# A change to a kernel

A Trainium2 kernel in raw Bass. Each change is traced through the code before it is run; then its result is given, and at the end why.

## The kernel

This version passes the check below. Parts that the changes do not touch are left out, as marked.

~~~python
import concourse.bass as bass
from concourse import mybir
from contextlib import ExitStack
def attention_and_ffn_block(
    nc: bass.Bass,
    x: bass.AP,
    wq: bass.AP,
    wk: bass.AP,
    wv: bass.AP,
    wo: bass.AP,
    su_in: bass.AP,
    su_mid: bass.AP,
# ... lines 13 to 21 left out
):
# ... lines 23 to 28 left out
    P = 128
    BATCH, T, C = x.shape
    NH, NKV, D = 32, 8, 64
    HALF = D // 2
    REP = NH // NKV
    CT = C // P
    TT = T // P
    F = w_down.shape[0]
    FT = F // P
    STEPS = NKV * TT
    EPS = 1e-5
    MASKED = -3.0e38
    KV_PER_TILE = P // HALF
    SIDES = NKV // KV_PER_TILE
    ROPE_JOBS = [("k", 0), ("q", 0), ("q", 1), ("q", 2), ("q", 3), ("q", 4), ("k", 1), ("q", 5), ("q", 6), ("q", 7)]
    JOBS = len(ROPE_JOBS)
    K_STACKED = 4 * 16
    Q_STACKED = REP * 2 * 16
    def job(kind, n):
# ... lines 48 to 69 stand in the diff
    HIDDEN_AFTER = {0: [0, 1], 1: [2, 3], 2: [4, 5], 3: [6, 7]}
    USES = [("x", 0, 0, 0), ("x", 0, 0, 1), ("k", 0, 0, 0), ("k", 0, 0, 1), ("q", 0, 0, 0), ("q", 0, 0, 1)]
    for b in range(BATCH):
        for n in range(4):
            for j in HIDDEN_AFTER[n]:
                if n and j == HIDDEN_AFTER[n][0]:
                    USES += [("q", b, n, 0), ("gate", b, j, 0), ("q", b, n, 1), ("up", b, j, 0)]
                else:
# ... lines 78 to 84 stand in the diff
    TURN = {what: u for u, what in enumerate(USES)}
    assert len(TURN) == len(USES)
# ... lines 87 to 94 left out
    with ctx:
        def sb(name, shape, dt=fp32):
            return ctx.enter_context(nc.sbuf_tensor(name, shape, dt))
# ... lines 98 to 118 stand in the diff
        su_in_sb = sb("su_in_sb", [P, CT])
        su_mid_sb = sb("su_mid_sb", [P, FT])
        x_in = sb("x_in", [P, TT, C])
# ... lines 122 to 125 left out
        var_eps = sb("var_eps", [P, TT])
        std = sb("std", [P, TT])
        rstd = sb("rstd", [P, TT])
# ... lines 129 to 157 stand in the diff
        O = ctx.enter_context(nc.psum_tensor("O", [P, 512], fp32))
        PROJ = ctx.enter_context(nc.psum_tensor("PROJ", [P, 2, 512], fp32))
# ... lines 160 to 171 stand in the diff
        w_lo = sem("w_lo")
        su_done = sem("su_done")
        fold_ready = sem("fold_ready")
        fold_scaled = sem("fold_scaled")
        fold_hi = sem("fold_hi")
        fold_lo = sem("fold_lo")
        butterfly = sem("butterfly")
        wd_done = sem("wd_done")
# ... lines 180 to 191 left out
        prod_done = sem("prod_done")
        rotated = sem("rotated")
        q_stacked = [sem("q_stacked0"), sem("q_stacked1")]
# ... lines 195 to 200 stand in the diff
        s_folded = sem("s_folded")
        max_done = sem("max_done")
# ... lines 203 to 208 left out
        pv_done = sem("pv_done")
        o_copied = sem("o_copied")
        o_split = sem("o_split")
        wo_added = sem("wo_added")
        out_stored = sem("out_stored")
        waited = {e: sem(f"waited_{e}") for e in ("sp", "pool", "dve")}
        def wait_apart(eng, name, semaphore, value):
# ... lines 216 to 245 stand in the diff
                    wait_apart(sp, "sp", rotated, (b * JOBS + job("k", side) + 1) * 2)
                    if n >= 2:
                        wait_apart(sp, "sp", s_ready, b * STEPS + TT * (n - 1))
# ... lines 249 to 251 left out
                def stack_q(n):
# ... lines 253 to 255 left out
                    for r in range(REP):
                        for part in range(2):
                            at = D * (r // 2) + HALF * part
                            sp.dma_start(q_stack[at:at + HALF, n % 2, r % 2, :],
                                         qy[HALF * r:HALF * (r + 1), n % 2, part, :]
# ... lines 261 to 276 stand in the diff
            sp.wait_ge(out_stored, 16 * (BATCH + 1))
        @block.gpsimd
        def _(pool):
# ... lines 280 to 286 left out
            def rotate(row, kind, n):
                if kind == "q" and n >= 2:
                    pool.wait_ge(*stacked(row, n - 2, q_stacked, Q_STACKED))
                if kind == "k" and (n or row):
                    prior, last = (row, KV_PER_TILE) if n else (row - 1, NKV)
                    for m in (2, 1):
# ... lines 293 to 305 stand in the diff
                v_src = src.rearrange("p (a two h c) -> p a two (h c)", two=2, h=h, c=C)
                v_dst = dst.rearrange("p (a two h c) -> p a two (h c)", two=2, h=h, c=C)
                if level:
                    pool.wait_ge(butterfly, 2 * level)
                nc.gpsimd.tensor_tensor(v_dst[:, :, 0, :], v_src[:, :, 0, :], v_src[:, :, 1, :], ALU.add
                                        ).then_inc(butterfly, 1)
                nc.gpsimd.tensor_tensor(v_dst[:, :, 1, :], v_src[:, :, 0, :], v_src[:, :, 1, :], ALU.subtract
# ... lines 313 to 326 stand in the diff
                rotate(b, "q", 0)
                pool.wait_ge(x_loaded, b * 16 + 16)
# ... lines 329 to 332 left out
                for n in range(STEPS + 2):
                    if n >= 2:
                        mask(n - 2)
                    for kind, m, row in rope_jobs(b, n, 1):
# ... lines 337 to 348 stand in the diff
            def load_table(function):
                nc.scalar.activation(spare[:, :], ident[:, 0:1], function)
            def x_high(row, c):
# ... lines 352 to 373 stand in the diff
                    act.wait_ge(proj_ready, filled)
                    nc.scalar.activation(v_sb[:, i, :], PROJ[:, bank, :], ACT.Copy).then_inc(v_done, 1)
# ... lines 376 to 381 left out
                def exps(n):
# ... lines 383 to 387 left out
                    last.then_inc(exp_done, 1)
                def t_copy(n):
                    act.wait_ge(t_ready, b * STEPS + n + 1)
# ... lines 391 to 412 stand in the diff
                            v_copy(part)
                        elif kind == "x" and part == 0:
# ... lines 415 to 419 left out
                    if n == STEPS - 1 and b + 1 < BATCH:
                        load_table(ACT.Silu)
# ... lines 422 to 429 stand in the diff
                return nc.vector.tensor_tensor(dst, full, high.bitcast(fp32), ALU.subtract)
            def low_scaled(dst, full, high):
# ... lines 432 to 438 stand in the diff
                    last = nc.vector.bn_stats(stats[:, t, :], x_in[:, t, :])
                last.then_inc(stats_done, 1)
# ... lines 441 to 454 left out
            def x_low(row, c):
                bank, _ = place("x", row, 0, c)
                dve.wait_ge(xt_hi_done, row * CT + c + 1)
                low(xt_p[1][:, c, :], PROJ[:, bank, :], xt_p[0][:, c, :]).then_inc(xt_done, 1)
            def products(row, kind, n, part):
                j = job(kind, n)
                bank, filled = place(kind, row, n, part)
# ... lines 462 to 475 stand in the diff
                dve.wait_ge(proj_ready, filled)
                if k >= 2:
                    dve.wait_ge(wo_added, (row + 1) * 2 * NKV + k - 1)
                a = acc[:, 2 * part:2 * part + 2, :]
                nc.vector.tensor_tensor(a, PROJ[:, bank, :].rearrange("p (t c) -> p t c", t=2), a, ALU.add
                                        ).then_inc(wo_added, 1)
            row_stats(0)
# ... lines 483 to 492 stand in the diff
            nc.vector.tensor_scalar(su_mid_sb[:, :], su_mid_sb[:, :], float(F) ** -0.5, None, ALU.mult).then_inc(su_done, 1)
# ... lines 494 to 505 left out
            for n in range(CT * 4):
                c, k = divmod(n, 4)
                if n + 1 < CT * 4:
                    fold_weights(n + 1)
# ... lines 510 to 535 stand in the diff
                    earlier = s_heads(n, 0) if n % TT else masked[:, :].rearrange("p (a k) -> p a k", a=1).to_broadcast([P, REP, P])
                    nc.vector.copy_predicated(own, later_key[:, :, :], earlier).then_inc(s_folded, 1)
                    dve.wait_ge(s_folded, b * STEPS + n + 1)
                    nc.vector.tensor_reduce(negmax[:, n % 2, :], own, axis=AX.X, op=ALU.max, negate=True
                                            ).then_inc(max_done, 1)
                def normalise(n):
# ... lines 542 to 546 left out
                    nc.vector.tensor_tensor(e, e, r, ALU.mult).then_inc(norm_done, 1)
                for j in HIDDEN_AFTER[0]:
# ... lines 549 to 556 stand in the diff
                    js = HIDDEN_AFTER[n]
                    hidden(js[0])
                    if n == 2 and b + 1 < BATCH:
# ... lines 560 to 576 stand in the diff
                        dve.wait_ge(rotated, (b * JOBS + JOBS) * 2)
                        row_normalised(b + 1)
                    for kind, row, m, part in fillers(b, n):
                        if kind == "wo":
                            wo_add(row, m, part)
                        elif kind == "x":
# ... lines 583 to 589 stand in the diff
        def _(pe):
            def three(dst, lhs, rhs, first=True, last=True):
# ... lines 592 to 598 stand in the diff
                    return wo_added, (row + 1) * 2 * NKV + 2 * n + part + 1
# ... lines 600 to 613 left out
            def transposed_x(row, c):
                dst = bank("x", row, 0, c)
                for t in range(TT):
                    pe.wait_ge(xn_done, row * TT + t + 1)
# ... lines 618 to 647 stand in the diff
                if n >= 4:
                    pe.wait_ge(fold_scaled, n - 3)
                for cc in range(CT):
# ... lines 651 to 668 stand in the diff
                    last.then_inc(proj_ready, 1)
                def hidden(name, j):
                    col = (2 * j + (name == "up")) * P
                    dst = bank(name, b, j, 0)
                    for c in range(CT):
                        last = three(dst, [a[:, c, col:col + P] for a in wgu_p], [a[:, c, :] for a in xt_p],
# ... lines 675 to 686 stand in the diff
                        pe.wait_ge(*stacked(b, g, q_stacked, Q_STACKED))
                        pe.wait_ge(*stacked(b, g, k_stacked, K_STACKED))
                    if n >= 2:
                        pe.wait_ge(exp_done, b * STEPS + n - 1)
# ... lines 691 to 698 left out
                def transposes(n):
# ... lines 700 to 704 left out
                    last.then_inc(t_ready, 1)
                def values_mixed(n):
                    g, i = divmod(n, TT)
# ... lines 708 to 722 stand in the diff
                    for j in HIDDEN_AFTER[n]:
                        alternate = n and j == HIDDEN_AFTER[n][0]
                        for part, name in enumerate(("gate", "up")):
                            if alternate:
                                project(b, "q", n, part)
# ... lines 728 to 737 stand in the diff
                        scores(n)
                    if 2 <= n <= STEPS + 1:
                        transposes(n - 2)
                    for kind, row, m, part in fillers(b, n):
# ... lines 742 to 745 left out
                        elif kind == "v":
# ... lines 747 to 753 stand in the diff
def kernel(**inputs):
# ... lines 755 to 758 left out
    NH, NKV, D, T = 32, 8, 64, 512
    C = a["L0_attn_x"].shape[2]
    F = a["L0_ffn_W_down"].shape[1]
    H, REP, FT = D // 2, NH // NKV, F // 128
    wq = a["L0_attn_Wq"].reshape(C, NKV, REP, 2, H).transpose(0, 1, 3, 2, 4).reshape(C, NH * D)
    wk = a["L0_attn_Wk"].reshape(C, NKV // 4, 4, 2, H).transpose(0, 1, 3, 2, 4).reshape(C, NKV * D)
# ... lines 765 to 771 left out
    cos = np.tile(np.cos(angle).astype(f4).T, (4, 1))
    sin = np.tile(np.sin(angle).astype(f4).T, (4, 1))
    had = np.ones((1, 1), f4)
    while had.shape[0] < 128:
        had = np.block([[had, had], [had, -had]])
# ... lines 777 to 785 left out
    for name, v in named.items():
        v = np.ascontiguousarray(v)
        arrays[name] = v
        args.append(nc.dram_tensor(name, v.shape, mybir.dt.from_np(v.dtype), kind="ExternalInput").ap())
    shape = a["L0_attn_x"].shape
    args.append(nc.dram_tensor("out", shape, mybir.dt.float32, kind="ExternalOutput").ap())
# ... lines 792 to 794 left out
~~~

## The check

Each version is built for the chip and then run in the instruction-level simulator with its race detector on. The run must end, and the outputs must be finite and agree with the reference within bounds. A version can fail by a data race, a semaphore race, a deadlock, NaN or inf, wrong values, a read of memory that it has not written, or a refusal by the build. The simulator fills memory that was never written with NaN and refuses most reads of bytes that still belong to an earlier tile.

## Change 1, to the kernel above

~~~diff
--- before.py
+++ after.py
@@ -48,22 +48,27 @@
         return ROPE_JOBS.index((kind, n))
     NEXT = 1
     LAST_SLOT = STEPS + 2
-    ROPE_SLOTS = {("q", 4, 0): (3, 4), ("k", 1, 0): (9, 10), ("q", 5, 0): (13, 14),
-                  ("q", 6, 0): (17, 18), ("q", 7, 0): (21, 22), ("k", 0, NEXT): (29, 30)}
+    ROPE_SLOTS = {("q", 4, 0): (3, 5), ("k", 1, 0): (7, 9), ("q", 5, 0): (11, 13),
+                  ("q", 6, 0): (15, 17), ("q", 7, 0): (19, 21), ("k", 0, NEXT): (29, 31)}
     NORM_SLOT = 24
+    WQ_SPLIT_IN_FFN = {1: 2, 2: 3, 3: 4}
+    WQ_SPLIT_SLOT = {4: 5, 11: 6, 17: 7}
+    WO_SPLIT_SLOT = {2: 0, 3: 1, **{4 * g + 4: g for g in range(2, NKV)}}
     def rope_jobs(b, n, stage):
         return [(kind, m, b + ahead) for (kind, m, ahead), slots in ROPE_SLOTS.items()
                 if slots[stage] == n and b + ahead < BATCH]
     def fillers(b, n):
         found = []
-        if n < TT - 1:
+        if 0 < n < TT - 1:
             found.append(("v", b, 0, n + 1))
         for part in range(2):
             found += [(kind, row, m, part) for kind, m, row in rope_jobs(b, n, part)]
         if n in (STEPS + 1, STEPS + 2) and b + 1 < BATCH:
             found.append(("q", b + 1, 0, n - STEPS - 1))
-        if n >= TT + 3 and (n + 1) % TT < 2:
-            found.append(("wo", b, (n + 1) // TT - 2, (n + 1) % TT))
+        if n >= TT + 3 and n % TT == 3:
+            found.append(("wo", b, n // TT - 1, 0))
+        if n >= 2 * TT + 1 and n % TT == 1:
+            found.append(("wo", b, n // TT - 2, 1))
         if n == NORM_SLOT + 1 and b + 1 < BATCH:
             found += [("x", b + 1, 0, c) for c in range(CT)]
         return found
@@ -78,7 +83,7 @@
                     USES += [("gate", b, j, 0), ("up", b, j, 0)]
                 if b and not n:
                     USES.append(("wo", b - 1, NKV - 1, j))
-        USES.append(("v", b, 0, 0))
+        USES += [("v", b, 0, 0), ("v", b, 0, 1)]
         for n in range(LAST_SLOT + 1):
             USES += fillers(b, n)
     USES += [("wo", BATCH - 1, NKV - 1, part) for part in range(2)]
@@ -98,21 +103,20 @@
         def sem(name):
             return ctx.enter_context(nc.semaphore(name))
         with ExitStack() as prologue:
-            wq_stage = prologue.enter_context(nc.sbuf_tensor("wq_stage", [P, CT, NH * D], fp32))
-            wo_stage = prologue.enter_context(nc.sbuf_tensor("wo_stage", [P, NH * D // P, C], fp32))
+            wq_stage = prologue.enter_context(nc.sbuf_tensor("wq_stage", [P, 2, 2, CT, 2 * P], fp32))
+            wo_stage = prologue.enter_context(nc.sbuf_tensor("wo_stage", [P, 2, 2, REP // 2, C], fp32))
             kv_stage = prologue.enter_context(nc.sbuf_tensor("kv_stage", [P, 2, CT, NKV * D], fp32))
-        wq_lo = sb("wq_lo", [P, CT, NH * D], f32r)
-        wo_lo = sb("wo_lo", [P, NH * D // P, C], f32r)
+        wq_ring = sb("wq_ring", [P, 2, 2, CT, 2 * P], f32r)
+        wo_ring = sb("wo_ring", [P, 2, 2, REP // 2, C], f32r)
         wk_lo = sb("wk_lo", [P, CT, NKV * D], f32r)
         wv_lo = sb("wv_lo", [P, CT, NKV * D], f32r)
-        wq_p = [sb("wq_hi", [P, CT, NH * D], f32r), wq_lo]
-        wo_p = [sb("wo_hi", [P, NH * D // P, C], f32r), wo_lo]
         wk_p = [sb("wk_hi", [P, CT, NKV * D], f32r), wk_lo]
         wv_p = [sb("wv_hi", [P, CT, NKV * D], f32r), wv_lo]
         wgu_p = [sb(f"wgu_{s}", [P, CT, 2 * F], f32r) for s in ("hi", "lo")]
-        wd_sb = sb("wd_sb", [P, FT, C])
-        cos_sb = sb("cos_sb", [P, T])
-        sin_sb = sb("sin_sb", [P, T])
+        wd_p = [sb(f"wd_{s}", [P, FT, C], f32r) for s in ("hi", "lo")]
+        wq_split_d = nc.dram_tensor("wq_split_d", [NKV, P, 2, CT, 2 * P], fp32).ap()
+        wo_split_d = nc.dram_tensor("wo_split_d", [NKV, P, 2, REP // 2, C], fp32).ap()
+        rope_sb = sb("rope_sb", [P, 2, T])
         ident = sb("ident", [P, P])
         later_key = sb("later_key", [P, REP, P], i8)
         masked = sb("masked", [P, 1])
@@ -129,29 +133,29 @@
         xt_p = [sb(f"xt_{s}", [P, CT, T], f32r) for s in ("hi", "lo")]
         v_sb = sb("v_sb", [P, TT, NKV * D])
         prod = sb("prod", [P, 4, T])
-        with ExitStack() as prologue:
-            gu_stage = prologue.enter_context(nc.sbuf_tensor("gu_stage", [P, CT, 2 * F], fp32))
-            down_stage = prologue.enter_context(nc.sbuf_tensor("down_stage", [P, FT * C], fp32))
+        gu_stage = sb("gu_stage", [P, CT, 2 * F])
         qy = sb("qy", [P, 2, 2, T])
         q_stack = sb("q_stack", [P, 2, REP // 2, T])
         k_stack = sb("k_stack", [P, 2, T])
-        o_lo = sb("o_lo", [P, REP // 2, T], f32r)
         ky = sb("ky", [P, 2, T])
+        h_p = [[t[:, n, :] for n in range(2)] for t in (sb("h_hi", [P, 2, T], f32r), sb("h_lo", [P, 2, T], f32r))]
         negmax = sb("negmax", [P, 2, REP])
         rowsum = sb("rowsum", [P, 2, REP])
         rinv = sb("rinv", [P, 2, REP])
         e_sb = sb("e_sb", [P, 2, REP, P])
         pt_sb = sb("pt_sb", [P, REP, P])
-        p_cur = sb("p_cur", [P, 2, REP, P])
-        p_prev = sb("p_prev", [P, 2, REP, P])
+        p_cur = sb("p_cur", [P, 4, REP, P])
+        p_prev = sb("p_prev", [P, 4, REP, P])
         scale_d_b = sb("scale_d_b", [P, C])
         had = sb("had", [P, 2, P])
-        o_p = [sb("o_hi", [P, REP // 2, T], f32r), o_lo]
+        o_p = [sb(f"o_{s}", [P, REP // 2, T], f32r) for s in ("hi", "lo")]
         xn = prod[:, 0:2, :].rearrange("p a (t c) -> p (a t) c", c=C)
         silu_sb = pt_sb[:, :, :].rearrange("p r q -> p (r q)")
         h_sb = [p_cur[:, n, :, :].rearrange("p r q -> p (r q)") for n in range(2)]
-        wd_stage = [down_stage[:, :], v_sb[:, :, :].rearrange("p a t -> p (a t)")]
-        scale_gu_b = [t[:, :, :, :].rearrange("p a r q -> p (a r q)") for t in (p_cur, p_prev)]
+        down_stage = p_prev[:, :, :, :].rearrange("p a r q -> p (a r q)")
+        wd_full = down_stage.rearrange("p (f c) -> p f c", f=FT)
+        wd_stage = [down_stage, v_sb[:, :, :].rearrange("p a t -> p (a t)")]
+        scale_gu_b = [p_cur[:, 2 * n:2 * n + 2, :, :].rearrange("p a r q -> p (a r q)") for n in range(2)]
         folded = e_sb[:, :, :, :].rearrange("p a r q -> p a (r q)")
         S = ctx.enter_context(nc.psum_tensor("S", [P, 2, 2, 2, 2 * P], fp32))
         TR = ctx.enter_context(nc.psum_tensor("TR", [P, REP, P], fp32))
@@ -160,12 +164,22 @@
         S4 = S[:, :, :, :, :].rearrange("p a b h k -> p (a b) (h k)")
         def s_heads(n, which):
             return S[:, n % 2, :, :, which * P:(which + 1) * P].rearrange("p b h k -> p (b h) k")
+        ident_in = sem("ident_in")
         consts_in = sem("consts_in")
-        kv_in = sem("kv_in")
-        wq_in = [sem("wq_in0"), sem("wq_in1")]
+        wk_in = sem("wk_in")
+        wv_in = sem("wv_in")
+        wq_raw = [sem("wq_raw0"), sem("wq_raw1")]
+        wq_hi_done = sem("wq_hi_done")
+        wq_split = sem("wq_split")
+        wq_saved = [sem("wq_saved0"), sem("wq_saved1")]
+        wq_loaded = [sem("wq_loaded0"), sem("wq_loaded1")]
+        wo_raw = [sem("wo_raw0"), sem("wo_raw1")]
+        wo_hi_done = sem("wo_hi_done")
+        wo_split = sem("wo_split")
+        wo_saved = [sem("wo_saved0"), sem("wo_saved1")]
+        wo_loaded = [sem("wo_loaded0"), sem("wo_loaded1")]
         gu_in = sem("gu_in")
         wd_in = sem("wd_in")
-        wo_in = sem("wo_in")
         scales_in = sem("scales_in")
         const_done = sem("const_done")
         w_hi = sem("w_hi")
@@ -195,6 +209,10 @@
         k_stacked = [sem("k_stacked0"), sem("k_stacked1")]
         silu_done = sem("silu_done")
         h_done = sem("h_done")
+        h_hi_done = sem("h_hi_done")
+        h_split = sem("h_split")
+        wd_scaled = sem("wd_scaled")
+        wd_hi_done = sem("wd_hi_done")
         down_done = sem("down_done")
         ffn_added = sem("ffn_added")
         s_ready = sem("s_ready")
@@ -216,30 +234,59 @@
             eng.wait_ge(semaphore, value)
             eng.sem_inc(waited[name], 1)
         block = ctx.enter_context(nc.Block())
-        CONSTS = 6
+        CONSTS = 5
         @block.sync
         def _(sp):
             tiles = lambda w: w.rearrange("(c p) n -> p c n", p=P)
+            def load_wq(b, m):
+                u = b * NKV + m
+                if u >= 2:
+                    row, n = divmod(u - 2, NKV)
+                    wait_apart(sp, "sp", prod_done, row * 2 * JOBS + 2 * job("q", n) + 2)
+                    if not row:
+                        sp.wait_ge(wq_saved[n % 2], 16 * (n // 2 + 1))
+                if not b:
+                    sp.dma_start(wq_stage[:, m % 2, 1, :, :], tiles(wq[:, m * 2 * P:(m + 1) * 2 * P])
+                                 ).then_inc(wq_raw[m % 2], 16)
+                else:
+                    sp.dma_start(wq_stage[:, m % 2, :, :, :], wq_split_d[m, :, :, :, :]).then_inc(wq_loaded[m % 2], 16)
+            def save_wq(m):
+                wait_apart(sp, "sp", wq_split, m + 1)
+                sp.dma_start(wq_split_d[m, :, :, :, :], wq_stage[:, m % 2, :, :, :]).then_inc(wq_saved[m % 2], 16)
+            def load_wo(b, g):
+                w = b * NKV + g
+                if w >= 2:
+                    row, n = divmod(w - 2, NKV)
+                    wait_apart(sp, "sp", wo_added, (row + 1) * 2 * NKV + 2 * n + 2)
+                    if not row:
+                        sp.wait_ge(wo_saved[n % 2], 16 * (n // 2 + 1))
+                if not b:
+                    sp.dma_start(wo_stage[:, g % 2, 1, :, :], wo[g * 2 * P:(g + 1) * 2 * P, :].rearrange("(m p) c -> p m c", p=P)
+                                 ).then_inc(wo_raw[g % 2], 16)
+                else:
+                    sp.dma_start(wo_stage[:, g % 2, :, :, :], wo_split_d[g, :, :, :, :]).then_inc(wo_loaded[g % 2], 16)
+            def save_wo(g):
+                wait_apart(sp, "sp", wo_split, g + 1)
+                sp.dma_start(wo_split_d[g, :, :, :, :], wo_stage[:, g % 2, :, :, :]).then_inc(wo_saved[g % 2], 16)
             sp.dma_start(x_in[:, :, :], x[0, :, :].rearrange("(t p) c -> p t c", p=P)).then_inc(x_loaded, 16)
-            for a, w in enumerate((wk, wv)):
-                sp.dma_start(kv_stage[:, a, :, :], tiles(w)).then_inc(kv_in, 16)
+            sp.dma_start(kv_stage[:, 0, :, :], tiles(wk)).then_inc(wk_in, 16)
+            load_wq(0, 0)
             sp.wait_ge(x_loaded, 16)
-            sp.dma_start(gu_stage[:, 0, :], w_gate_up[0:P, :]).then_inc(gu_in, 16)
-            sp.wait_ge(kv_in, 32)
-            sp.dma_start(gu_stage[:, 1, :], w_gate_up[P:2 * P, :]).then_inc(gu_in, 16)
-            sp.dma_start(wd_stage[0].rearrange("p (f c) -> p f c", f=FT),
-                         w_down.rearrange("(f p) c -> p f c", p=P)).then_inc(wd_in, 16)
+            for c in range(CT):
+                sp.dma_start(gu_stage[:, c, :], w_gate_up[c * P:(c + 1) * P, :]).then_inc(gu_in, 16)
             for n in range(2):
                 sp.dma_start(scale_gu_b[n], scale_gate_up[n:n + 1, :].partition_broadcast(P)
                               ).then_inc(scales_in, 16)
             sp.dma_start(scale_d_b[:, :], scale_down.partition_broadcast(P)).then_inc(scales_in, 16)
-            sp.wait_ge(gu_in, CT * 16)
-            for c in range(CT):
-                sp.dma_start(wq_stage[:, c, :], wq[c * P:(c + 1) * P, :]).then_inc(wq_in[c], 16)
-            sp.wait_ge(wq_in[0], 16)
-            sp.dma_start(wo_stage[:, :, :], wo.rearrange("(m p) c -> p m c", p=P)).then_inc(wo_in, 16)
-            sp.wait_ge(fold_ready, CT * 4)
-            sp.wait_ge(butterfly, 6)
+            sp.wait_ge(wk_in, 16)
+            sp.dma_start(wd_stage[0].rearrange("p (f c) -> p f c", f=FT),
+                         w_down.rearrange("(f p) c -> p f c", p=P)).then_inc(wd_in, 16)
+            load_wq(0, 1)
+            sp.dma_start(kv_stage[:, 1, :, :], tiles(wv)).then_inc(wv_in, 16)
+            load_wo(0, 0)
+            load_wo(0, 1)
+            save_wq(0)
+            save_wq(1)
             for b in range(BATCH):
                 def stack_k(n):
                     side, j = divmod(n, KV_PER_TILE)
@@ -261,16 +308,50 @@
                                          ).then_inc(q_stacked[n % 2], 16)
                 stack_k(0)
                 stack_q(0)
+                load_wq(b, 2)
                 if b + 1 < BATCH:
                     wait_apart(sp, "sp", acc_init, b + 1)
                     sp.dma_start(x_in[:, :, :], x[b + 1, :, :].rearrange("(t p) c -> p t c", p=P)
                                  ).then_inc(x_loaded, 16)
                 stack_q(1)
+                load_wq(b, 3)
                 stack_k(1)
+                for m in (2, 3):
+                    if not b:
+                        save_wq(m)
+                    load_wq(b, m + 2)
+                if not b:
+                    save_wq(4)
                 for n in range(2, NKV):
                     order = (stack_q, stack_k) if n == KV_PER_TILE else (stack_k, stack_q)
                     for stack in order:
                         stack(n)
+                    if not b and n == 2:
+                        save_wo(0)
+                        save_wo(1)
+                        save_wq(5)
+                    if not b and n == 4:
+                        save_wq(6)
+                    if not b and n == 5:
+                        save_wq(7)
+                    if 3 <= n <= 4:
+                        load_wq(b, n + 3)
+                    if 5 <= n <= 6 and b + 1 < BATCH:
+                        load_wq(b + 1, n - 5)
+                    if n >= 3:
+                        if not b and n >= 5:
+                            save_wo(n - 3)
+                        load_wo(b, n - 1)
+                if not b:
+                    save_wo(5)
+                load_wo(b, 7)
+                if b + 1 < BATCH:
+                    if not b:
+                        save_wo(6)
+                    load_wo(b + 1, 0)
+                    if not b:
+                        save_wo(7)
+                    load_wo(b + 1, 1)
                 wait_apart(sp, "sp", wo_added, (b + 1) * 2 * NKV + 2 * NKV)
                 sp.dma_start(out[b, :, :].rearrange("(t p) c -> p t c", p=P),
                              acc[:, :, :]).then_inc(out_stored, 16)
@@ -293,13 +374,12 @@
                         pool.wait_ge(*stacked(prior, last - m, k_stacked, K_STACKED))
                 pool.wait_ge(prod_done, row * 2 * JOBS + 2 * job(kind, n) + 2)
                 y = qy[:, n % 2, :, :] if kind == "q" else ky[:, :, :]
-                nc.gpsimd.tensor_tensor(y[:, 0, :], prod[:, 0, :], prod[:, 2, :], ALU.subtract
+                nc.gpsimd.tensor_tensor(y[:, 0, :], prod[:, 0, :], prod[:, 3, :], ALU.subtract
                                         ).then_inc(rotated, 1)
-                nc.gpsimd.tensor_tensor(y[:, 1, :], prod[:, 3, :], prod[:, 1, :], ALU.add
+                nc.gpsimd.tensor_tensor(y[:, 1, :], prod[:, 2, :], prod[:, 1, :], ALU.add
                                         ).then_inc(rotated, 1)
             rotate(0, "k", 0)
             pool.wait_ge(wd_in, 16)
-            pool.wait_ge(w_lo, 1)
             for level in range(3):
                 src, dst = wd_stage[level % 2], wd_stage[(level + 1) % 2]
                 h = 1 << level
@@ -313,14 +393,14 @@
                                         ).then_inc(butterfly, 1)
             for b in range(BATCH):
                 def mask(n):
-                    if n >= 2:
-                        pool.wait_ge(pv_done, b * STEPS + n - 1)
+                    if n >= 4:
+                        pool.wait_ge(pv_done, b * STEPS + n - 3)
                     wait_apart(pool, "pool", t_copied, b * STEPS + n + 1)
-                    nc.gpsimd.affine_select(out=p_cur[:, n % 2, :, :], in_=pt_sb[:, :, :], compare_op=ALU.is_ge,
+                    nc.gpsimd.affine_select(out=p_cur[:, n % 4, :, :], in_=pt_sb[:, :, :], compare_op=ALU.is_ge,
                                             fill=0.0, base=0, pattern=[[0, REP], [1, P]],
                                             channel_multiplier=-1).then_inc(p_masked, 1)
                     if n % TT:
-                        nc.gpsimd.affine_select(out=p_prev[:, n % 2, :, :], in_=pt_sb[:, :, :],
+                        nc.gpsimd.affine_select(out=p_prev[:, n % 4, :, :], in_=pt_sb[:, :, :],
                                                 compare_op=ALU.is_gt, fill=0.0, base=0,
                                                 pattern=[[0, REP], [-1, P]],
                                                 channel_multiplier=1).then_inc(p_masked, 1)
@@ -337,12 +417,12 @@
                         rotate(row, kind, m)
         @block.scalar
         def _(act):
-            act.dma_start(ident[:, :], identity).then_inc(consts_in, 16)
+            act.dma_start(ident[:, :], identity).then_inc(ident_in, 16)
             act.dma_start(had[:, :, :], hadamard.rearrange("s p n -> p s n")).then_inc(consts_in, 16)
             act.dma_start(su_in_sb[:, :], su_in).then_inc(consts_in, 16)
             act.dma_start(su_mid_sb[:, :], su_mid).then_inc(consts_in, 16)
-            act.dma_start(cos_sb[:, :], cos).then_inc(consts_in, 16)
-            act.dma_start(sin_sb[:, :], sin).then_inc(consts_in, 16)
+            act.dma_start(rope_sb[:, 0, :], cos).then_inc(consts_in, 16)
+            act.dma_start(rope_sb[:, 1, :], sin).then_inc(consts_in, 16)
             def deviation(row):
                 act.wait_ge(var_done, row + 1)
                 nc.scalar.activation(std[:, :], var_eps[:, :], ACT.Sqrt).then_inc(std_done, 1)
@@ -352,22 +432,32 @@
                 bank, filled = place("x", row, 0, c)
                 act.wait_ge(proj_ready, filled)
                 nc.scalar.activation(xt_p[0][:, c, :], PROJ[:, bank, :], ACT.Copy).then_inc(xt_hi_done, 1)
+            def wq_high(m):
+                act.wait_ge(wq_raw[m % 2], 16 * (m // 2 + 1))
+                nc.scalar.activation(wq_ring[:, m % 2, 0, :, :], wq_stage[:, m % 2, 1, :, :], ACT.Copy, scale=D ** -0.5
+                                     ).then_inc(wq_hi_done, 1)
+            def wo_high(g):
+                act.wait_ge(wo_raw[g % 2], 16 * (g // 2 + 1))
+                nc.scalar.activation(wo_ring[:, g % 2, 0, :, :], wo_stage[:, g % 2, 1, :, :], ACT.Copy
+                                     ).then_inc(wo_hi_done, 1)
             deviation(0)
-            act.wait_ge(kv_in, 32)
-            nc.scalar.activation(wk_p[0][:, :, :], kv_stage[:, 0, :, :], ACT.Copy)
-            nc.scalar.activation(wv_p[0][:, :, :], kv_stage[:, 1, :, :], ACT.Copy).then_inc(w_hi, 1)
+            act.wait_ge(wk_in, 16)
+            nc.scalar.activation(wk_p[0][:, :, :], kv_stage[:, 0, :, :], ACT.Copy).then_inc(w_hi, 1)
             x_high(0, 0)
             x_high(0, 1)
+            wq_high(0)
             for n in range(CT * 4):
                 c, k = divmod(n, 4)
                 act.wait_ge(fold_scaled, n + 1)
                 nc.scalar.activation(wgu_p[0][:, c, k * 512:(k + 1) * 512], folded[:, n % 2, :], ACT.Copy
                                      ).then_inc(fold_hi, 1)
-            for c in range(CT):
-                act.wait_ge(wq_in[c], 16)
-                nc.scalar.activation(wq_p[0][:, c, :], wq_stage[:, c, :], ACT.Copy, scale=D ** -0.5).then_inc(w_hi, 1)
-            act.wait_ge(wo_in, 16)
-            nc.scalar.activation(wo_p[0][:, :, :], wo_stage[:, :, :], ACT.Copy).then_inc(w_hi, 1)
+            wq_high(1)
+            act.wait_ge(wv_in, 16)
+            nc.scalar.activation(wv_p[0][:, :, :], kv_stage[:, 1, :, :], ACT.Copy).then_inc(w_hi, 1)
+            def wd_high(n):
+                act.wait_ge(wd_scaled, n + 1)
+                nc.scalar.activation(wd_p[0][:, 2 * n:2 * n + 2, :], wd_full[:, 2 * n:2 * n + 2, :], ACT.Copy
+                                     ).then_inc(wd_hi_done, 1)
             for b in range(BATCH):
                 def v_copy(i):
                     bank, filled = place("v", b, 0, i)
@@ -391,22 +481,36 @@
                     if n >= 1:
                         act.wait_ge(p_masked, b * MASKS + masks_upto(n - 1))
                     nc.scalar.activation(pt_sb[:, :, :], TR[:, :, :], ACT.Copy).then_inc(t_copied, 1)
-                def o_copy(n):
-                    i = n % TT
-                    act.wait_ge(pv_done, b * STEPS + n + 1)
-                    nc.scalar.activation(o_p[0][:, :, i * P:(i + 1) * P],
-                                         O[:, 0:2 * P].rearrange("p (m q) -> p m q", m=2), ACT.Copy
+                def o_copy(pair):
+                    i = 2 * pair % TT
+                    act.wait_ge(pv_done, b * STEPS + 2 * pair + 2)
+                    nc.scalar.activation(o_p[0][:, :, i * P:(i + 2) * P],
+                                         O[:, :].rearrange("p (m q) -> p m q", m=2), ACT.Copy
                                          ).then_inc(o_copied, 1)
+                def h_high(j):
+                    act.wait_ge(h_done, b * FT + j + 1)
+                    if j >= 2:
+                        act.wait_ge(down_done, b * FT + j - 1)
+                    nc.scalar.activation(h_p[0][j % 2], h_sb[j % 2], ACT.Copy).then_inc(h_hi_done, 1)
                 silu(0)
                 silu(1)
+                h_high(0)
+                if not b:
+                    for n in range(FT // 2):
+                        wd_high(n)
                 for n in range(1, 4):
                     hidden = HIDDEN_AFTER[n]
                     if n == 3 and b + 1 < BATCH:
                         deviation(b + 1)
                     for j in hidden:
                         silu(j)
+                        h_high(j - 1)
+                    if not b:
+                        wq_high(WQ_SPLIT_IN_FFN[n])
+                h_high(FT - 1)
                 load_table(ACT.Exp)
                 v_copy(0)
+                v_copy(1)
                 for n in range(LAST_SLOT + 1):
                     for kind, row, m, part in fillers(b, n):
                         if kind == "v":
@@ -422,8 +526,12 @@
                     for kind, row, m, part in fillers(b, n):
                         if kind == "x" and part == 1:
                             x_high(row, part)
-                    if n >= 3:
-                        o_copy(n - 3)
+                    if n >= 4 and n % 2 == 0:
+                        o_copy((n - 4) // 2)
+                    if not b and n in WQ_SPLIT_SLOT:
+                        wq_high(WQ_SPLIT_SLOT[n])
+                    if not b and n in WO_SPLIT_SLOT:
+                        wo_high(WO_SPLIT_SLOT[n])
         @block.vector
         def _(dve):
             def low(dst, full, high):
@@ -432,7 +540,6 @@
                 return nc.vector.scalar_tensor_tensor(out=dst, in0=full, scalar=D ** -0.5, in1=high.bitcast(fp32),
                                                       op0=ALU.mult, op1=ALU.subtract)
             dve.sem_inc(wo_added, 2 * NKV)
-            dve.wait_ge(consts_in, CONSTS * 16)
             def row_stats(row):
                 dve.wait_ge(x_loaded, row * 16 + 16)
                 for t in range(TT):
@@ -462,14 +569,22 @@
                 if part == 0 and (j or row):
                     dve.wait_ge(rotated, (row * JOBS + j) * 2)
                 dve.wait_ge(proj_ready, filled)
-                nc.vector.tensor_tensor(prod[:, 3 * part, :], PROJ[:, bank, :], cos_sb[:, :], ALU.mult)
-                nc.vector.tensor_tensor(prod[:, 1 + part, :], PROJ[:, bank, :], sin_sb[:, :], ALU.mult
+                both = PROJ[:, bank, :].rearrange("p (a t) -> p a t", a=1).to_broadcast([P, 2, T])
+                nc.vector.tensor_tensor(prod[:, 2 * part:2 * part + 2, :], both, rope_sb[:, :, :], ALU.mult
                                         ).then_inc(prod_done, 1)
-            def o_low(row, n):
-                i = n % TT
-                dve.wait_ge(o_copied, row * STEPS + n + 1)
-                low(o_p[1][:, :, i * P:(i + 1) * P], O[:, 0:2 * P].rearrange("p (m q) -> p m q", m=2),
-                    o_p[0][:, :, i * P:(i + 1) * P]).then_inc(o_split, 1)
+            def o_low(row, pair):
+                i = 2 * pair % TT
+                dve.wait_ge(o_copied, (row * STEPS) // 2 + pair + 1)
+                low(o_p[1][:, :, i * P:(i + 2) * P], O[:, :].rearrange("p (m q) -> p m q", m=2),
+                    o_p[0][:, :, i * P:(i + 2) * P]).then_inc(o_split, 1)
+            def wq_low(m):
+                dve.wait_ge(wq_hi_done, m + 1)
+                low_scaled(wq_ring[:, m % 2, 1, :, :], wq_stage[:, m % 2, 1, :, :], wq_ring[:, m % 2, 0, :, :]
+                           ).then_inc(wq_split, 1)
+            def wo_low(g):
+                dve.wait_ge(wo_hi_done, g + 1)
+                low(wo_ring[:, g % 2, 1, :, :], wo_stage[:, g % 2, 1, :, :], wo_ring[:, g % 2, 0, :, :]
+                    ).then_inc(wo_split, 1)
             def wo_add(row, g, part):
                 bank, filled = place("wo", row, g, part)
                 k = 2 * g + part
@@ -483,10 +598,11 @@
             row_rstd(0)
             row_normalised(0)
             dve.wait_ge(w_hi, 1)
-            low(wk_p[1][:, :, :], kv_stage[:, 0, :, :], wk_p[0][:, :, :])
-            low(wv_p[1][:, :, :], kv_stage[:, 1, :, :], wv_p[0][:, :, :]).then_inc(w_lo, 1)
+            low(wk_p[1][:, :, :], kv_stage[:, 0, :, :], wk_p[0][:, :, :]).then_inc(w_lo, 1)
             for c in range(CT):
                 x_low(0, c)
+            wq_low(0)
+            dve.wait_ge(consts_in, CONSTS * 16)
             products(0, "k", 0, 0)
             products(0, "k", 0, 1)
             nc.vector.tensor_scalar(su_in_sb[:, :], su_in_sb[:, :], float(C) ** -0.5, None, ALU.mult).then_inc(su_done, 1)
@@ -510,26 +626,36 @@
                 dve.wait_ge(fold_hi, n + 1)
                 low(wgu_p[1][:, c, k * 512:(k + 1) * 512], folded[:, n % 2, :],
                     wgu_p[0][:, c, k * 512:(k + 1) * 512]).then_inc(fold_lo, 1)
-            for c in range(CT):
-                dve.wait_ge(w_hi, c + 2)
-                low_scaled(wq_p[1][:, c, :], wq_stage[:, c, :], wq_p[0][:, c, :]).then_inc(w_lo, 1)
-            products(0, "q", 0, 0)
-            products(0, "q", 0, 1)
-            dve.wait_ge(w_hi, CT + 2)
-            low(wo_p[1][:, :, :], wo_stage[:, :, :], wo_p[0][:, :, :]).then_inc(w_lo, 1)
-            for n in range(FT // 2):
+                if n == 3:
+                    products(0, "q", 0, 0)
+                    products(0, "q", 0, 1)
+            wq_low(1)
+            dve.wait_ge(w_hi, 2)
+            low(wv_p[1][:, :, :], kv_stage[:, 1, :, :], wv_p[0][:, :, :]).then_inc(w_lo, 1)
+            def wd_scale(n):
                 dve.wait_ge(fold_ready, CT * 4 + n + 1)
                 for k in range(2):
                     last = nc.vector.scalar_tensor_tensor(
-                        out=wd_sb[:, 2 * n + k, :], in0=S4[:, n, k * C:(k + 1) * C],
+                        out=wd_full[:, 2 * n + k, :], in0=S4[:, n, k * C:(k + 1) * C],
                         scalar=su_mid_sb[:, 2 * n + k:2 * n + k + 1], in1=scale_d_b[:, :], op0=ALU.mult, op1=ALU.mult)
-                last.then_inc(wd_done, 1)
+                last.then_inc(wd_scaled, 1)
+            def wd_low(n):
+                dve.wait_ge(wd_hi_done, n + 1)
+                low(wd_p[1][:, 2 * n:2 * n + 2, :], wd_full[:, 2 * n:2 * n + 2, :], wd_p[0][:, 2 * n:2 * n + 2, :]
+                    ).then_inc(wd_done, 1)
             for b in range(BATCH):
                 def hidden(j):
                     bank, filled = place("up", b, j, 0)
+                    if j >= 2:
+                        dve.wait_ge(h_split, b * FT + j - 1)
                     dve.wait_ge(silu_done, b * FT + j + 1)
                     dve.wait_ge(proj_ready, filled)
                     nc.vector.tensor_tensor(h_sb[j % 2], PROJ[:, bank, :], silu_sb, ALU.mult).then_inc(h_done, 1)
+                    if j >= 1:
+                        h_low(j - 1)
+                def h_low(j):
+                    dve.wait_ge(h_hi_done, b * FT + j + 1)
+                    low(h_p[1][j % 2], h_sb[j % 2], h_p[0][j % 2]).then_inc(h_split, 1)
                 def fold(n):
                     wait_apart(dve, "dve", s_ready, b * STEPS + n + 1)
                     own = s_heads(n, 1)
@@ -549,8 +675,13 @@
                     hidden(j)
                     if b:
                         if not j:
-                            o_low(b - 1, STEPS - 1)
+                            o_low(b - 1, STEPS // 2 - 1)
                         wo_add(b - 1, NKV - 1, j)
+                if not b:
+                    for n in range(FT // 2):
+                        wd_scale(n)
+                    for n in range(FT // 2):
+                        wd_low(n)
                 for n in range(1, 4):
                     products(b, "q", n, 0)
                     products(b, "q", n, 1)
@@ -560,17 +691,24 @@
                         row_stats(b + 1)
                     for j in js[1:]:
                         hidden(j)
-                dve.wait_ge(down_done, b + 1)
+                    if not b:
+                        wq_low(WQ_SPLIT_IN_FFN[n])
+                h_low(FT - 1)
+                dve.wait_ge(down_done, (b + 1) * FT)
                 dve.wait_ge(acc_init, b + 1)
                 nc.vector.tensor_tensor(acc[:, :, :], S4[:, :, 0:C], acc[:, :, :], ALU.add).then_inc(ffn_added, 1)
                 dve.wait_ge(ffn_added, b + 1)
                 for n in range(LAST_SLOT + 1):
                     if n < STEPS:
                         fold(n)
-                    if 4 <= n:
-                        o_low(b, n - 4)
                     if 1 <= n <= STEPS:
                         normalise(n - 1)
+                    if n >= 5 and n % 2:
+                        o_low(b, (n - 5) // 2)
+                    if not b and n in WQ_SPLIT_SLOT:
+                        wq_low(WQ_SPLIT_SLOT[n])
+                    if not b and n in WO_SPLIT_SLOT:
+                        wo_low(WO_SPLIT_SLOT[n])
                     if n == 1 and b + 1 < BATCH:
                         row_rstd(b + 1)
                     if n == NORM_SLOT and b + 1 < BATCH:
@@ -583,7 +721,7 @@
                             x_low(row, part)
                         elif kind != "v":
                             products(row, kind, m, part)
-            o_low(BATCH - 1, STEPS - 1)
+            o_low(BATCH - 1, STEPS // 2 - 1)
             for part in range(2):
                 wo_add(BATCH - 1, NKV - 1, part)
         @block.tensor
@@ -592,7 +730,6 @@
                 nc.tensor.matmul(dst, lhs[0], rhs[0], start=first, stop=False)
                 nc.tensor.matmul(dst, lhs[0], rhs[1], start=False, stop=False)
                 return nc.tensor.matmul(dst, lhs[1], rhs[0], start=False, stop=last)
-            pe.wait_ge(consts_in, CONSTS * 16)
             def has_read(u):
                 what, row, n, part = USES[u]
                 if what == "wo":
@@ -618,30 +755,42 @@
                     last = nc.tensor.transpose(dst[:, t * P:(t + 1) * P], xn[:, t, c * P:(c + 1) * P], ident[:, :])
                 last.then_inc(proj_ready, 1)
             def project(row, kind, n, part):
-                w = wq_p if kind == "q" else wk_p
-                col = (2 * n + part) * P
                 dst = bank(kind, row, n, part)
                 pe.wait_ge(xt_done, row * CT + CT)
+                if kind == "q":
+                    u = row * NKV + n
+                    w, col = [wq_ring[:, n % 2, a, :, :] for a in range(2)], part * P
+                    if not row:
+                        pe.wait_ge(wq_split, n + 1)
+                    else:
+                        pe.wait_ge(wq_loaded[n % 2], 16 * ((u - NKV) // 2 + 1))
+                else:
+                    w, col = wk_p, (2 * n + part) * P
                 for c in range(CT):
                     last = three(dst, [a[:, c, col:col + P] for a in w], [a[:, c, :] for a in xt_p],
                                  c == 0, c == CT - 1)
                 last.then_inc(proj_ready, 1)
             def project_out(row, g, part):
                 dst = bank("wo", row, g, part)
-                pe.wait_ge(o_split, row * STEPS + TT * g + 2 * part + 2)
+                pe.wait_ge(o_split, (row * STEPS + TT * g) // 2 + part + 1)
+                if not row:
+                    pe.wait_ge(wo_split, g + 1)
+                else:
+                    pe.wait_ge(wo_loaded[g % 2], 16 * (((row - 1) * NKV + g) // 2 + 1))
                 for t in range(2):
                     for m in range(2):
                         tok = (2 * part + t) * P
                         last = three(dst[:, t * C:(t + 1) * C], [a[:, m, tok:tok + P] for a in o_p],
-                                     [a[:, 2 * g + m, :] for a in wo_p], m == 0, m == 1)
+                                     [wo_ring[:, g % 2, a, m, :] for a in range(2)], m == 0, m == 1)
                 last.then_inc(proj_ready, 1)
+            pe.wait_ge(ident_in, 16)
             for c in range(CT):
                 transposed_x(0, c)
-            def first_heads(kind, parts_split):
-                pe.wait_ge(w_lo, parts_split)
+            pe.wait_ge(w_lo, 1)
+            for kind in ("k", "q"):
                 for part in range(2):
                     project(0, kind, 0, part)
-            first_heads("k", 1)
+            pe.wait_ge(consts_in, CONSTS * 16)
             pe.wait_ge(gu_in, CT * 16)
             for n in range(CT * 4):
                 c, k = divmod(n, 4)
@@ -651,18 +800,17 @@
                     last = nc.tensor.matmul(S4[:, n % 4, :], had[:, c * cc, :], gu_stage[:, cc, k * 512:(k + 1) * 512],
                                             start=cc == 0, stop=cc == CT - 1)
                 last.then_inc(fold_ready, 1)
-            first_heads("q", 1 + CT)
-            pe.wait_ge(butterfly, 6)
-            for n in range(FT // 2):
-                pe.wait_ge(fold_scaled, CT * 4 - 3 + n)
-                nc.tensor.matmul(S4[:, n, :], had[:, 0, :], wd_stage[1][:, n * 512:(n + 1) * 512],
-                                 start=True, stop=True).then_inc(fold_ready, 1)
             pe.wait_ge(fold_lo, CT * 4)
-            pe.wait_ge(wd_done, FT // 2)
-            pe.wait_ge(w_lo, CT + 2)
+            def down_weights():
+                pe.wait_ge(butterfly, 6)
+                for n in range(FT // 2):
+                    nc.tensor.matmul(S4[:, n, :], had[:, 0, :], wd_stage[1][:, n * 512:(n + 1) * 512],
+                                     start=True, stop=True).then_inc(fold_ready, 1)
             for b in range(BATCH):
                 def values(i):
                     dst = bank("v", b, 0, i)
+                    if not b:
+                        pe.wait_ge(w_lo, 2)
                     for c in range(CT):
                         last = three(dst, [a[:, c, i * P:(i + 1) * P] for a in xt_p], [a[:, c, :] for a in wv_p],
                                      c == 0, c == CT - 1)
@@ -675,12 +823,13 @@
                                      c == 0, c == CT - 1)
                     last.then_inc(proj_ready, 1)
                 def down(j):
-                    pe.wait_ge(h_done, b * FT + j + 1)
+                    pe.wait_ge(h_split, b * FT + j + 1)
+                    if not b and j % 2 == 0:
+                        pe.wait_ge(wd_done, j // 2 + 1)
                     for t in range(TT):
-                        last = nc.tensor.matmul(S4[:, t, 0:C], h_sb[j % 2][:, t * P:(t + 1) * P], wd_sb[:, j, :],
-                                                start=j == 0, stop=j == FT - 1)
-                    if j == FT - 1:
-                        last.then_inc(down_done, 1)
+                        last = three(S4[:, t, 0:C], [a[j % 2][:, t * P:(t + 1) * P] for a in h_p],
+                                     [a[:, j, :] for a in wd_p], j == 0, j == FT - 1)
+                    last.then_inc(down_done, 1)
                 def scores(n):
                     g, i = divmod(n, TT)
                     if i == 0:
@@ -708,15 +857,15 @@
                     pe.wait_ge(p_masked, b * MASKS + masks_upto(n) - (1 if i else 0))
                     if n < TT:
                         pe.wait_ge(v_done, b * TT + n + 1)
-                    if n >= 1:
-                        pe.wait_ge(o_split, b * STEPS + n)
+                    if n >= 2 and n % 2 == 0:
+                        pe.wait_ge(o_split, (b * STEPS + n) // 2)
                     for earlier in range(2 if i else 1):
                         if earlier:
                             pe.wait_ge(p_masked, b * MASKS + masks_upto(n))
                         p = (p_cur, p_prev)[earlier]
                         for odd in range(2):
-                            last = nc.tensor.matmul(O[odd * D:(odd + 1) * D, 0:2 * P].rearrange("p (m q) -> p m q", m=2),
-                                                    v_sb[:, i - earlier, g * D:(g + 1) * D], p[:, n % 2, odd:REP:2, :],
+                            last = nc.tensor.matmul(O[odd * D:(odd + 1) * D, :].rearrange("p (m s q) -> p m s q", m=2, s=2)[:, :, n % 2, :],
+                                                    v_sb[:, i - earlier, g * D:(g + 1) * D], p[:, n % 4, odd:REP:2, :],
                                                     start=earlier == 0, stop=i == 0 or earlier == 1)
                     last.then_inc(pv_done, 1)
                 for n in range(4):
@@ -728,10 +877,14 @@
                             hidden(name, j)
                         if b and not n:
                             project_out(b - 1, NKV - 1, j)
-                        if j:
-                            down(j - 1)
+                        if j >= 2:
+                            down(j - 2)
+                    if not b and not n:
+                        down_weights()
+                down(FT - 2)
+                values(0)
                 down(FT - 1)
-                values(0)
+                values(1)
                 pe.wait_ge(ffn_added, b + 1)
                 for n in range(LAST_SLOT + 1):
                     if n < STEPS:
@@ -747,7 +900,8 @@
                             values(part)
                         else:
                             project(row, kind, m, part)
-                    if n >= 3:
+                    if n >= 4 and n % 2 == 0:
+                        values_mixed(n - 4)
                         values_mixed(n - 3)
             for part in range(2):
                 project_out(BATCH - 1, NKV - 1, part)
~~~

### Trace

1. Hunks in order.
- Slot tables and `fillers`: rope, wq-split and wo-split slots, two `wo` rules, `v` at slots 1 and 2.
- `USES`: adds `("v", b, 0, 1)`.
- Allocations: `wq_ring`, `wo_ring`, `wd_p`, DRAM `wq_split_d`/`wo_split_d`, `rope_sb`, permanent `gu_stage`, `h_p`, four-deep `p_cur`/`p_prev`. `down_stage` becomes a view, and the `scale_gu_b` views now both lie in `p_cur`.
- Semaphores: `ident_in`, raw/hi/split/saved/loaded families, `h_split`, `wd_scaled`. `CONSTS` is 5.
- SP: load/save of weight tiles.
- Pool: `prod` indices, mask depth, `w_lo` wait gone.
- ACT, DVE, PE: per-tile splits, paired `o_copy`/`o_low`, `down` on split operands, `O` used over 512 columns.

2. Space and aliasing. `wq_stage` and `wq_ring` are both [P,2,2,2,256] in 4 bytes, 8192 B; the wo pair matches too; `kv_stage` is 8192 B against `wk_lo` plus `wv_lo` at 4096 B each. The prologue stack closes before the rings are made, so each ring lies on its stage. Could `wq_low` destroy its own input? It reads `wq_stage[:, m % 2, 1]` and writes `wq_ring[:, m % 2, 1]`, the same bytes element for element, after `dve.wait_ge(wq_hi_done, m + 1)`. High goes to index 0, which holds nothing live. `save_wq` then stores both halves in ring layout. Full wq and wo high/low (64 KiB) leave and about 56 KiB arrives, so space does not grow.

3. Prologue. ACT issues five `consts_in` DMAs: 80 = 5·16. PE takes `ident_in` before the transposes; DVE takes `consts_in` before `products`. `load_table` reads `ident` on ACT later, behind `proj_ready` from PE. PE runs k0 then q0; q0 needs `wq_split` 1, from `wq_low(0)`, fed by `wq_high(0)` ahead of ACT's fold loop. `products(0,"q",0,·)` inside fold n=3 finds q0 already issued on PE. No cycle.

4. Removed pool wait `w_lo`. Butterfly writes `v_sb`, then `p_prev`, then `v_sb`; `scale_gu_b` now sits wholly in `p_cur`, and `down_stage` is 2048 floats, as `p_prev` is. `down_weights` waits `butterfly` 6, so `wd_scale`, after `fold_ready`, writes `wd_full` once the pool has read it. S4 was last used by the fold, and `pe.wait_ge(fold_lo, CT * 4)` covers that.

5. `down(0)` starts in S4[:, 0..3] on `wd_done` 1. Might `wd_scale(3)` still be reading bank 3? All four `wd_scale` precede `wd_low(0)` on DVE, whose queue the Trainium skill calls strict FIFO; its completion raises `wd_done`. The `v_sb` overwrite by `v_copy(0)` follows PE's later `proj_ready`.

6. h pipeline, row 0. DVE: hidden(0), hidden(1), h_low(0), wd_scale ×4, wd_low ×4. ACT: silu(0), silu(1), h_high(0), wd_high ×4. hidden(2) waits `h_split` 1 before reusing `h_sb[0]`. h_high(2) waits `down_done` 1, PE's down(0) after hidden(2)'s matmuls; h_low(2) inherits that through `h_hi_done`. End: h_high(7) waits `down_done` 6, down(5) at j=7. down(6), values(0), down(7), values(1) then match `USES`, whose PROJ entries are v0, v1.

7. wq ring. load(0,2) waits `prod_done` 2·1+2=4 (q0) and `wq_saved[0]` 16. Split 2, 3, 4 fall after FFN n=1, 2, 3; q2 and q3 project at n=2, 3, one iteration after their splits. load(0,4) waits q2 (8) and saved 32. q4 at slot 3 has `wq_split` 5. wq 5 splits at slot 4 for q5 at 11; load 6 follows q4's second part (slot 5), split at 11 for q6 at 15; load 7 follows q5 (slot 13), split at 17 for q7 at 19. load(1,0) waits q6 and saved[0] 64, load(1,1) q7 and saved[1] 64, so the DRAM reads follow completed saves. Row 1 waits `wq_loaded[n%2]` at 16, 32, and so on; only one load per parity is ever open.

8. wo ring. `wo` part 0 at 7, 11, …, 31 gives g=0..6; part 1 at 9, …, 33 the same; g=7 goes to the next row. load_wo(0,2) waits 16+0+2=18 (slot 9) before wo_high(2) at 12; load_wo(0,7) waits g=5 (slot 29) before slot 32. load_wo(1,0) waits slot 33 and saved[0] 64. load_wo(1,1) waits 32, met in the next row's n=0, which needs no further SP work.

9. SP as a deadlock suspect. scores(8) needs stack 2: it lies before save_wo(0). Stack 3 lies behind save_wq(5) (slot 4), needed at slot 12. Stack 4 lies behind load_wo(0,2), slot 9, needed at 16. Stack 5 is behind slot 13, needed at 20. Stack 6 is behind slot 17, needed at 24; stack 7 behind slot 21, needed at 28. Pool's rotate(q5) at 13, q6 at 17 and q7 at 21 need stacks 3, 4, 5, all reachable earlier. Every edge points backwards in slots.

10. O bank. Step n writes `[:, :, n % 2, :]`; each step's groups are finished before the next step's open. Does the odd step's `start` damage the even sum? The Trainium skill says `first_mm` clears bits over bank and quadrants but not data, so a finished even half stays. PE runs values 0, 1 at slot 4; o_copy(0) waits `pv_done` 2; o_low(0) at DVE slot 5; values(2) at slot 6 waits `o_split` 1. Last: pair 15 at ACT slot 34, o_low in the next row. Row 1's values(0) has no wait, yet `project_out(0,7,1)` on PE already waited `o_split` 16.

11. `o_p` reuse: pair 2 overwrites columns 0–255 at slot 8 after `pv_done` 6, behind project_out part 0 of slot 7 on PE; part 1 (slot 9) precedes pair 3 (slot 10). project_out at 9 needs `o_split` 2 from DVE slot 7.

12. ACT/DVE in shared slots. At slot 12, DVE's wo_low(2) waits ACT's wo_high(2), behind o_copy(4), behind PE slot 12's values_mixed; PE has no PROJ filler there. At 17 ACT needs t_copy, exps(17), whose `max_done` comes from DVE's fold(17) ahead of wq_low(7), and load 7. No loop.

13. Rotation: prod holds x1cos, x1sin, x2cos, x2sin; `0 − 3` and `2 + 1` are right. The broadcast multiply has one PSUM input, which is legal. Mask(n) waits `pv_done` n−3, freeing slot n−4. Row 1's first masks follow t_copied, itself after row 0's last o_copy.

14. Weighing. The riskiest access is a tile load overwriting a ring slot: closed by the `prod_done`/`wo_added` wait plus `wq_saved`/`wo_saved`. Left-out `place`, `has_read` and `scores` bodies remain unseen. No printed line yields a failure; the forecast is a pass.

Verdict before the run: it passes the check (chance of passing: 77 in 100).

### Result

The version read memory that it had not written, or went out of bounds.

~~~text
RuntimeError: Attempt to read data for sbuf tensor wq_stage (id: 6) accessed memory that's potentially conflicting with
  - wq_ring (line 102, 
~~~

## Trying a fix

The message refuses a read through `wq_stage` of bytes now owned by `wq_ring`; it is cut after line 102, which belongs to `wq_ring`. `wq_high(0)` writes `wq_ring[:, 0, 0]` and `wq_low(0)` writes `wq_ring[:, 0, 1]`. After `wq_split` reaches 1, the added `save_wq(0)` reads both halves through `wq_stage[:, m % 2, :, :, :]`. The order and the bytes are right, but the tensor is the overlaid one. `save_wo` has the same slip. From row 1 the loads write through the stage while PE reads the ring, the reverse mix. A repair must give every access to a slot one owner. Making each stage an fp32 view of its ring covers raw loads, saves and reloads together. The rings then come before `kv_stage`, so that `wk_lo` and `wv_lo` still overlay it.

~~~diff
--- before.py
+++ after.py
@@ -103,10 +103,10 @@
         def sem(name):
             return ctx.enter_context(nc.semaphore(name))
-        with ExitStack() as prologue:
-            wq_stage = prologue.enter_context(nc.sbuf_tensor("wq_stage", [P, 2, 2, CT, 2 * P], fp32))
-            wo_stage = prologue.enter_context(nc.sbuf_tensor("wo_stage", [P, 2, 2, REP // 2, C], fp32))
-            kv_stage = prologue.enter_context(nc.sbuf_tensor("kv_stage", [P, 2, CT, NKV * D], fp32))
         wq_ring = sb("wq_ring", [P, 2, 2, CT, 2 * P], f32r)
         wo_ring = sb("wo_ring", [P, 2, 2, REP // 2, C], f32r)
+        wq_stage = wq_ring[:, :, :, :, :].bitcast(fp32)
+        wo_stage = wo_ring[:, :, :, :, :].bitcast(fp32)
+        with ExitStack() as prologue:
+            kv_stage = prologue.enter_context(nc.sbuf_tensor("kv_stage", [P, 2, CT, NKV * D], fp32))
         wk_lo = sb("wk_lo", [P, CT, NKV * D], f32r)
         wv_lo = sb("wv_lo", [P, CT, NKV * D], f32r)
~~~

Stage and ring become two dtypes of one tensor, so no save, reload or matmul meets a foreign owner. Addresses, sizes and all waits stay as they were: two rings, then 8192 bytes of `kv_stage` under `wk_lo` and `wv_lo`. The new risk is that the build refuses float32r matmul operands whose tensor a DMA wrote as fp32. The DMAs themselves see fp32 on both sides, hence no cast. Later faults that the early stop hid remain possible. Chance of passing: 72 in 100.

The patched version was refused by the build.

~~~text
DOES NOT COMPILE: [INTERNAL_ERROR] [NCC_INLA001] Unhandled exception with message: === BIR verification failed ===
Reason: Instruction output is consumed by FP32r matmult I-10233 but is not rounded to FP32r
Instruction: I-54
Opcode: DMACopy
Instruction Source: (DMACopy: I-54)Source Kernel "kernel:"File "kernel.py",line 249
Output index: 0
Argument AP:
Access Pattern: [[2048,128],[256,2],[1,256]]
Offset: 512
Memory Location: {wq_ring}@SB<0,16512>(128x8192)#Internal DebugInfo: <wq_ring||[128, 2, 2, 2, 256]>
[cut]
~~~

### A second try, on top of the first

The first cause went untested: its patch fell short at the build. Memory location `wq_ring` has float32r matmul readers, and DMACopy I-54 writes it at offset 512, access pattern [[2048,128],[256,2],[1,256]]: slot 0, half 1, which is the raw load in `load_wq(0, 0)`. An fp32 DMA does not round. The raw load in `load_wo` does the same. So raw weights need fp32 storage of their own, saves must read the rings, and reloads here are made to name a float32r destination. The Trainium skill's DMA page calls that a cast, possible only from GpSimd. Hence `wq_stage` becomes a separate 4096-byte tensor, `wo_stage` takes `gu_stage` bytes after the fold, and Pool issues the reloads, each behind the release and save waits that SP used. Row-1 `wo` tile g goes at slot 4g+4, after the release, which for g of 2 and more is at 4g+1.

~~~diff
--- before.py
+++ after.py
@@ -105,6 +105,5 @@
         wq_ring = sb("wq_ring", [P, 2, 2, CT, 2 * P], f32r)
         wo_ring = sb("wo_ring", [P, 2, 2, REP // 2, C], f32r)
-        wq_stage = wq_ring[:, :, :, :, :].bitcast(fp32)
-        wo_stage = wo_ring[:, :, :, :, :].bitcast(fp32)
+        wq_stage = sb("wq_stage", [P, 2, CT, 2 * P])
         with ExitStack() as prologue:
             kv_stage = prologue.enter_context(nc.sbuf_tensor("kv_stage", [P, 2, CT, NKV * D], fp32))
@@ -135,4 +134,5 @@
         prod = sb("prod", [P, 4, T])
         gu_stage = sb("gu_stage", [P, CT, 2 * F])
+        wo_stage = gu_stage[:, :, 0:REP // 2 * C].rearrange("p s (m c) -> p s m c", m=REP // 2)
         qy = sb("qy", [P, 2, 2, T])
         q_stack = sb("q_stack", [P, 2, REP // 2, T])
@@ -240,4 +240,6 @@
             tiles = lambda w: w.rearrange("(c p) n -> p c n", p=P)
             def load_wq(b, m):
+                if b:
+                    return
                 u = b * NKV + m
                 if u >= 2:
@@ -246,13 +248,12 @@
                     if not row:
                         sp.wait_ge(wq_saved[n % 2], 16 * (n // 2 + 1))
-                if not b:
-                    sp.dma_start(wq_stage[:, m % 2, 1, :, :], tiles(wq[:, m * 2 * P:(m + 1) * 2 * P])
-                                 ).then_inc(wq_raw[m % 2], 16)
-                else:
-                    sp.dma_start(wq_stage[:, m % 2, :, :, :], wq_split_d[m, :, :, :, :]).then_inc(wq_loaded[m % 2], 16)
+                sp.dma_start(wq_stage[:, m % 2, :, :], tiles(wq[:, m * 2 * P:(m + 1) * 2 * P])
+                             ).then_inc(wq_raw[m % 2], 16)
             def save_wq(m):
                 wait_apart(sp, "sp", wq_split, m + 1)
-                sp.dma_start(wq_split_d[m, :, :, :, :], wq_stage[:, m % 2, :, :, :]).then_inc(wq_saved[m % 2], 16)
+                sp.dma_start(wq_split_d[m, :, :, :, :], wq_ring[:, m % 2, :, :, :].bitcast(fp32)).then_inc(wq_saved[m % 2], 16)
             def load_wo(b, g):
+                if b:
+                    return
                 w = b * NKV + g
                 if w >= 2:
@@ -261,12 +262,9 @@
                     if not row:
                         sp.wait_ge(wo_saved[n % 2], 16 * (n // 2 + 1))
-                if not b:
-                    sp.dma_start(wo_stage[:, g % 2, 1, :, :], wo[g * 2 * P:(g + 1) * 2 * P, :].rearrange("(m p) c -> p m c", p=P)
-                                 ).then_inc(wo_raw[g % 2], 16)
-                else:
-                    sp.dma_start(wo_stage[:, g % 2, :, :, :], wo_split_d[g, :, :, :, :]).then_inc(wo_loaded[g % 2], 16)
+                sp.dma_start(wo_stage[:, g % 2, :, :], wo[g * 2 * P:(g + 1) * 2 * P, :].rearrange("(m p) c -> p m c", p=P)
+                             ).then_inc(wo_raw[g % 2], 16)
             def save_wo(g):
                 wait_apart(sp, "sp", wo_split, g + 1)
-                sp.dma_start(wo_split_d[g, :, :, :, :], wo_stage[:, g % 2, :, :, :]).then_inc(wo_saved[g % 2], 16)
+                sp.dma_start(wo_split_d[g, :, :, :, :], wo_ring[:, g % 2, :, :, :].bitcast(fp32)).then_inc(wo_saved[g % 2], 16)
             sp.dma_start(x_in[:, :, :], x[0, :, :].rearrange("(t p) c -> p t c", p=P)).then_inc(x_loaded, 16)
             sp.dma_start(kv_stage[:, 0, :, :], tiles(wk)).then_inc(wk_in, 16)
@@ -284,4 +282,5 @@
             load_wq(0, 1)
             sp.dma_start(kv_stage[:, 1, :, :], tiles(wv)).then_inc(wv_in, 16)
+            sp.wait_ge(fold_ready, CT * 4)
             load_wo(0, 0)
             load_wo(0, 1)
@@ -379,4 +378,16 @@
                 nc.gpsimd.tensor_tensor(y[:, 1, :], prod[:, 2, :], prod[:, 1, :], ALU.add
                                         ).then_inc(rotated, 1)
+                later, m = divmod(row * NKV + n + 2, NKV)
+                if kind == "q" and 0 < later < BATCH:
+                    wait_apart(pool, "pool", prod_done, row * 2 * JOBS + 2 * job("q", n) + 2)
+                    if not row:
+                        pool.wait_ge(wq_saved[n % 2], 16 * (n // 2 + 1))
+                    pool.dma_start(wq_ring[:, m % 2, :, :, :], wq_split_d[m, :, :, :, :]).then_inc(wq_loaded[m % 2], 16)
+            def reload_wo(b, g):
+                row, n = divmod(b * NKV + g - 2, NKV)
+                wait_apart(pool, "pool", wo_added, (row + 1) * 2 * NKV + 2 * n + 2)
+                if not row:
+                    pool.wait_ge(wo_saved[n % 2], 16 * (n // 2 + 1))
+                pool.dma_start(wo_ring[:, g % 2, :, :, :], wo_split_d[g, :, :, :, :]).then_inc(wo_loaded[g % 2], 16)
             rotate(0, "k", 0)
             pool.wait_ge(wd_in, 16)
@@ -414,4 +425,6 @@
                     if n >= 2:
                         mask(n - 2)
+                    if b and n >= TT and n % TT == 0:
+                        reload_wo(b, n // TT - 1)
                     for kind, m, row in rope_jobs(b, n, 1):
                         rotate(row, kind, m)
@@ -435,9 +448,9 @@
             def wq_high(m):
                 act.wait_ge(wq_raw[m % 2], 16 * (m // 2 + 1))
-                nc.scalar.activation(wq_ring[:, m % 2, 0, :, :], wq_stage[:, m % 2, 1, :, :], ACT.Copy, scale=D ** -0.5
+                nc.scalar.activation(wq_ring[:, m % 2, 0, :, :], wq_stage[:, m % 2, :, :], ACT.Copy, scale=D ** -0.5
                                      ).then_inc(wq_hi_done, 1)
             def wo_high(g):
                 act.wait_ge(wo_raw[g % 2], 16 * (g // 2 + 1))
-                nc.scalar.activation(wo_ring[:, g % 2, 0, :, :], wo_stage[:, g % 2, 1, :, :], ACT.Copy
+                nc.scalar.activation(wo_ring[:, g % 2, 0, :, :], wo_stage[:, g % 2, :, :], ACT.Copy
                                      ).then_inc(wo_hi_done, 1)
             deviation(0)
@@ -580,9 +593,9 @@
             def wq_low(m):
                 dve.wait_ge(wq_hi_done, m + 1)
-                low_scaled(wq_ring[:, m % 2, 1, :, :], wq_stage[:, m % 2, 1, :, :], wq_ring[:, m % 2, 0, :, :]
+                low_scaled(wq_ring[:, m % 2, 1, :, :], wq_stage[:, m % 2, :, :], wq_ring[:, m % 2, 0, :, :]
                            ).then_inc(wq_split, 1)
             def wo_low(g):
                 dve.wait_ge(wo_hi_done, g + 1)
-                low(wo_ring[:, g % 2, 1, :, :], wo_stage[:, g % 2, 1, :, :], wo_ring[:, g % 2, 0, :, :]
+                low(wo_ring[:, g % 2, 1, :, :], wo_stage[:, g % 2, :, :], wo_ring[:, g % 2, 0, :, :]
                     ).then_inc(wo_split, 1)
             def wo_add(row, g, part):
~~~

Every writer of the rings now has a float32r output, and no tensor is read over another's bytes. Counts of `wq_loaded` and `wo_loaded` keep their order, and the reload waits point to earlier slots. Risks are 4096 more bytes per partition, which the printed tensors leave room for, whether the build counts the casting Pool DMA as rounding, and the new waits on Pool among left-out lines. Hidden faults elsewhere also lower the odds. Chance of passing: 57 in 100.

The patched version passed the check.

The run confirms the ownership fault is gone and that the build takes Pool's casting reloads; no chip ran the patched version. It cures the fault, since both saves now read the rings under the name that wrote them. It orders more than that needs: the `wo` raw loads now wait for the whole fold, because `wo_stage` was placed in the bytes of `gu_stage`. "A repair must give every access to a slot one owner" is false: `kv_stage` and `wk_lo` pass sharing bytes. "raw weights need fp32 storage of their own" is false for the same reason: the raw loads into `kv_stage` use the bytes of `wk_lo` and `wv_lo`.

## Why change 1 failed

The rule is in the check's text: the simulator "refuses most reads of bytes that still belong to an earlier tile". Before the change nothing was saved: each part of `wq_stage`, `wo_stage` and `kv_stage` was read under its own name for the last time by the `low` or `low_scaled` that wrote its bytes as the low half, and PE read those bytes only under the newer name. By the code a chip would have moved the same bytes, so the fault lay with the checker only (not run).

The first try met a second rule, from the build: a DMA from a kernel input into a location read by a float32r matmul has to round its output. The raw load had escaped it by naming the stage.

The trace in hindsight. Step 2 went wrong. It saw that "each ring lies on its stage", tested only whether bytes are overwritten, and passed on with "`save_wq` then stores both halves in ring layout". It assumed that equal addresses make the two names interchangeable. The line `sp.dma_start(wq_split_d[m, :, :, :, :], wq_stage[:, m % 2, :, :, :])`, set beside `wq_high` writing `wq_ring`, shows otherwise: index 0 of a row-0 tile is never written as `wq_stage` at all. Steps 7 and 8 traced the semaphores of these transfers but not the names at either end, and step 14 called the ring loads closed by waits, which order accesses and do not settle ownership. Its "No printed line yields a failure" was false as well, since the store is printed in the diff. Step 7's "only one load per parity is ever open" holds up, and the patched version keeps it. Step 2's 8192 bytes recount correctly.

To carry over. Where a change gives two tensor names to the same SBUF bytes, list for each read, DMA stores included, the name under which those bytes were last written; ordering and equal layout do not satisfy a simulator that tracks ownership by tensor. Before merging the names, check that every load of a kernel input into a tensor read by float32r matmuls rounds its output.
